# A change to a kernel

A Trainium2 kernel in Tile for eight cores. Each change is traced through the code before it is run; then its result is given, and at the end why.

## The kernel

This version passes the check below.

~~~python
from contextlib import ExitStack
import numpy as np
from concourse import bass, mybir
from concourse.libnrt import PhysicalAddress, get_dma_mask_from_physical, logical_to_physical_core_id
from concourse.masks import make_identity
F32 = mybir.dt.float32
BF16 = mybir.dt.bfloat16
ALU = mybir.AluOpType
ACT = mybir.ActivationFunctionType
AX = mybir.AxisListType
POOL = mybir.EngineType.Pool
P = 128
NT = 2
NE = 8
EPS = 1e-5
SCALE = float(1.0 / np.sqrt(8.0))
ORDER = """
wu:T wu:T wu:T wu:T wu:T wu:T wu:T wu:T wu:T wu:T wu:T wu:T bn1:D wkT_p:T wk4_:A bn0:D aggr1:D aggr0:D cT_p:T
ctxT_:D wqT_p:T lnln:A K_p1:T xc1:P lnexp:A xn_0:D xn_1:D wvT_p:T woC_p:T wq4_:A xnT_p0:T xc0:P xnT_0:D K_p0:T
K1:A xnT_p1:T tgexp:A xnT_1:D qb0:T q_p0:T tgA:D wvT_:A COLL:P V_p:T tgB:D K0:A qA0:D qb1:T q_p1:T qB0:A sqB0:T
qA1:A stB0:T tgC:D bos_:P V0:D sqA0:T qB1:D sqA1:T woCT_:A stA1:T mxB0:D mxA0:D mB0:T V1:A exB0:A sqB1:T mxA1:D
stA0:T mA0:T avB0:T exA0:A mxB1:D mA1:T exA1:A stB1:T mB1:T exB1:A rec_B0:D avA0:T avA1:T nrmB0:D avB1:T
rec_A0:D nrmA0:D rec_A1:D nrmA1:D oT_p0:T silutab:A ycb0:T ycb1:T oT_0:D yc_p0:T rec_B1:D nrmB1:D oT_p1:T yb1:T
oT_1:D x2c_0:A sqr0:A ycT_p0:T ve0:D yc_p1:T pw0:P y_p1:T ycT_0:A sh0:T rmx_0:D ua0:T ub0:T nm_0:D x2c_1:A
sqr1:A ycT_p1:T ssh0:A ha0:T ve1:D ycT_1:D sh1:T ua1:T rst_0:P th_0:A ash0:D den_0:D ha1:T sia0:A rmx_1:D
rc_0:D pw1:P rst_1:P ssh1:A hb1:T nm_1:D th_1:A ee_0:D rS_0:D sbi_0:D ash1:D den_1:D tps1:T top_0:D rc_1:D
sia1:A gate_0:D ee_1:D ub1:T aTs1:A aa0:D fac_0:P idf_0:P dga0:P rS_1:D sib1:A dns1:T sbi_1:D ab1:D yb0:T
y_p0:T top_1:D tpa0:T aTa0:A fac_1:P idf_1:D gate_1:D aa1:D dgb0:P hb0:T sib0:A dga1:D tps0:T aTs0:A ab0:D
dgb1:P tpa1:T aTa1:A tpb1:T tpb0:T aTb1:D dns0:T dna0:T aTb0:A dna1:T dnb1:T dnb0:T fin0:A fin1:D
""".split()
BANK = dict(
    wkT=0, cT=1, wqT=0, K1=1, wvT=2, woC=3, xnT0=0, K0=4, xnT1=5, q0=6, V=2, q1=5, sqB0=6, stB0=4, sqA0=0, sqA1=5,
    stA1=3, sqB1=6, stA0=2, oB0=4, stB1=5, oA0=2, oA1=3, oB1=5, oT0=2, yc0=4, yc1=6, oT1=5, y1=2, ycT0=4, sh0=4,
    ua0=5, ub0=3, ycT1=6, ha0=0, sh1=6, ua1=1, ha1=4, hb1=0, tps1=6, ub1=4, y0=6, tpa0=0, hb0=5, tps0=4, tpa1=4,
    tpb1=5, tpb0=3,
)
def input_shard_spec():
    return {
        "x": (("core_a", "core_b", "hbm"), None, None),
        "ctx_1024": (("core_a", "core_b", "hbm"), None, None),
    }
def kernel(tc, ins, outs):
    nc = tc.nc
    x, ctx, out = ins["x"], ins["ctx_1024"], outs[0]
    with (
        tc.sbuf_pool(name="const", bufs=1) as cp,
        tc.psum_pool(name="psum", bufs=1) as pp,
        tc.manual_schedule(),
        ExitStack() as stack,
    ):
        ps = {}
        def bank(name, shape, dtype=F32):
            ps[name] = pp.tile(shape, dtype, name="ps_" + name, tag=f"bank{BANK[name]}", bufs=1)
            return ps[name]
        def sb(name, shape, dtype=BF16):
            return cp.tile(shape, dtype, name=name)
        def per_tile(name, shape, dtype=BF16):
            return [sb(f"{name}{t}", shape, dtype) for t in range(NT)]
        def copy(eng, dst, src):
            (nc.scalar.copy if eng == "A" else nc.vector.tensor_copy)(dst, src)
        x_sb = sb("x_sb", [P, NT, 2, P])
        c_sb = sb("c_sb", [P, NT, P])
        w_q, w_k, w_v, w_o = (sb(n, [P, P]) for n in ("w_q", "w_k", "w_v", "w_o"))
        bq4 = sb("bq4", [1, 4 * 136])
        bvo, gg, eb = sb("bvo", [P, 2]), sb("gg", [P, 2]), sb("eb", [P, NE])
        swr = sb("swr", [P, 2 * P + NE])
        rw = sb("rw", [P, NE])
        w1, w2, w3 = (sb(n, [P, NE, P]) for n in ("w1", "w2", "w3"))
        sw2 = sb("sw2", [P, P])
        xr = x.rearrange("b s d -> (b s) d").rearrange("(t p) d -> p t d", p=P)
        cr = ctx.rearrange("b s d -> (b s) d").rearrange("(t p) d -> p t d", p=P)
        nc.sync.dma_start(out=x_sb[:, :, 1, :], in_=xr)
        nc.sync.dma_start(out=w_k[:], in_=ins["L0_xattn_Wk"][:, :])
        nc.sync.dma_start(out=c_sb[:], in_=cr)
        nc.sync.dma_start(out=w_q[:], in_=ins["L0_xattn_Wq"][:, :])
        nc.sync.dma_start(out=w_v[:], in_=ins["L0_xattn_Wv"][:, :])
        nc.sync.dma_start(out=w_o[:], in_=ins["L0_xattn_Wo"][:, :])
        nc.sync.dma_start(out=swr[:, 0:P], in_=ins["L0_ffn_sw1"][:, :])
        nc.sync.dma_start(out=swr[:, P:2 * P], in_=ins["L0_ffn_sw3"][:, :])
        nc.sync.dma_start(out=w1[:], in_=ins["L0_ffn_w1"].rearrange("e d h -> d e h"))
        nc.sync.dma_start(out=w3[:], in_=ins["L0_ffn_w3"].rearrange("e d h -> d e h"))
        nc.sync.dma_start(out=sw2[:], in_=ins["L0_ffn_sw2"][:, :])
        nc.sync.dma_start(out=w2[:], in_=ins["L0_ffn_w2"].rearrange("e d h -> d e h"))
        nc.scalar.preload_act_table_set("natural_log_exp_and_others")
        ident = sb("ident", [P, P])
        make_identity(nc, ident[:])
        gath = [sb(f"gath{t}", [P, 8, P]) for t in range(NT)]
        vbd = sb("vbd", [P, NT, 16, 2, 9])
        wk4 = sb("wk4", [P, 4 * 160])
        wq4 = sb("wq4", [P, 4 * 136])
        epsb = sb("epsb", [P, 1], F32)
        ones = sb("ones", [1, P])
        mhalf = sb("mhalf", [P, 1], F32)
        ci = sb("ci", [P, 2, P])
        nc.vector.memset(bq4[:], 0.0)
        nc.vector.memset(epsb[:], EPS)
        nc.vector.memset(ones[:], 1.0)
        nc.vector.memset(wk4[:], 0.0)
        nc.vector.memset(wq4[:], 0.0)
        nc.vector.tensor_scalar(ci[:, 0, :], ident[:], -1.0 / P, None, ALU.add)
        nc.vector.tensor_copy(ci[:, 1, :], ident[:])
        nc.vector.memset(gath[0][:].bitcast(F32), 0.0)
        nc.vector.memset(vbd[:], 0.0)
        def diag_q(ap):
            return ap.rearrange("p (i c) -> p i c", c=136)[:, :, 0:P].rearrange("p i (j e) -> p i j e", e=32)[:, :, :, 0:8]
        for i in range(4):
            nc.gpsimd.dma_start(
                out=diag_q(bq4[:])[:, i],
                in_=ins["L0_xattn_bq"][:].unsqueeze(0).rearrange("o (j i d) -> o i j d", i=4, d=8)[:, i])
        nc.gpsimd.dma_start(out=gg[:, 0:1], in_=ins["g_xattn"][:].partition_broadcast(P))
        nc.gpsimd.dma_start(out=gg[:, 1:2], in_=ins["g_ffn"][:].partition_broadcast(P))
        nc.gpsimd.dma_start(out=bvo[:, 0:1], in_=ins["L0_xattn_bv"][:].unsqueeze(1))
        nc.gpsimd.dma_start(out=bvo[:, 1:2], in_=ins["L0_xattn_bo"][:].unsqueeze(1))
        nc.gpsimd.dma_start(out=rw[:], in_=ins["L0_ffn_router_w"][:, :])
        nc.gpsimd.dma_start(out=eb[:], in_=ins["L0_ffn_expert_bias"][:].partition_broadcast(P))
        nc.gpsimd.memset(mhalf[:], -0.5)
        nc.gpsimd.memset(vbd[0:64, :, :, 0, 8:9], 1.0)
        nc.gpsimd.memset(vbd[64:128, :, :, 1, 8:9], 1.0)
        nc.gpsimd.memset(gath[1][:].bitcast(F32), 0.0)
        nc.gpsimd.tensor_scalar(swr[:, 2 * P:], rw[:], -0.5, None, ALU.mult)
        warm = pp.tile([P, P], F32, name="warm", tag="warm", bufs=1)
        cc = [None]
        wqT, wvT = sb("wqT", [P, P]), sb("wvT", [P, P])
        woCT = sb("woCT", [P, 2, P])
        ctxT = sb("ctxT", [P, NT, P])
        mv, rs = sb("mv", [P, NT, 2], F32), sb("rs", [P, NT], F32)
        tg, bos = sb("tg", [P, 2], F32), sb("bos", [P, 1])
        st6 = per_tile("st6", [P, 6], F32)
        xn, xnT = per_tile("xn", [P, P]), per_tile("xnT", [P, P])
        ktj, qt4 = per_tile("ktj", [P, 4, P]), per_tile("qt4", [P, 4, P])
        mneg = per_tile("mneg", [P, 2, 4, 2])
        pt = per_tile("pt", [P, 4, 4, 64])
        rec = per_tile("rec", [64, 2, 8, 2], F32)
        on, oT = per_tile("on", [64, 2, 16, 8]), per_tile("oT", [P, P])
        x2c, x2j, ycT = per_tile("x2c", [P, P]), per_tile("x2j", [P, P]), per_tile("ycT", [P, P])
        var, rs2, rst, fac, rS, S = (per_tile(n, [P, 1], F32) for n in ("var", "rs2", "rst", "fac", "rS", "S"))
        rmx, nm = per_tile("rmx", [P, 1], F32), per_tile("nm", [P, 1], F32)
        th, den, rc, ee, sbi, top, gate = (
            per_tile(n, [P, NE], F32) for n in ("th", "den", "rc", "ee", "sbi", "top", "gate"))
        idf, dgt = per_tile("idf", [P, P]), per_tile("dgt", [P, NE, P])
        sil, act, actT = (per_tile(n, [P, NE + 1, P]) for n in ("sil", "act", "actT"))
        osb = per_tile("osb", [P, P])
        one = {}
        two = {}
        def stage(table):
            def deco(f):
                table[f.__name__] = f
                return f
            return deco
        def transpose_to(name, srcs, shape):
            b = bank(name, shape, BF16)
            for k, s in enumerate(srcs):
                nc.tensor.transpose(b[:, k] if len(shape) == 3 else b[:], s, ident[:])
        @stage(one)
        def COLL(e):
            cc[0] = stack.enter_context(
                tc.collective(replica_groups=[list(range(8))], shared_outs=[g[:] for g in gath], sems=NT))
        @stage(one)
        def wu(e):
            nc.tensor.matmul(warm[:], lhsT=ident[:], rhs=ident[:], start=True, stop=True)
        @stage(one)
        def wkT_p(e):
            transpose_to("wkT", [w_k[:]], [P, P])
        @stage(one)
        def wk4_(e):
            copy(e, wk4[:].rearrange("p (j c) -> p j c", c=160)[:, :, 0:32], ps["wkT"][:].rearrange("p (j c) -> p j c", c=32))
        @stage(one)
        def wqT_p(e):
            transpose_to("wqT", [w_q[:]], [P, P])
        @stage(one)
        def wq4_(e):
            copy(e, diag_q(wq4[:]), ps["wqT"][:].rearrange("p (j i d) -> p i j d", i=4, d=8))
        @stage(one)
        def cT_p(e):
            transpose_to("cT", [c_sb[:, t, :] for t in range(NT)], [P, NT, P])
        @stage(one)
        def ctxT_(e):
            copy(e, ctxT[:], ps["cT"][:])
        @stage(one)
        def wvT_p(e):
            transpose_to("wvT", [w_v[:]], [P, P])
        @stage(one)
        def wvT_(e):
            copy(e, wvT[:], ps["wvT"][:])
        @stage(one)
        def woC_p(e):
            b = bank("woC", [P, 2, P])
            nc.tensor.matmul(b[:], lhsT=w_o[:], rhs=ci[:], start=True, stop=True)
        @stage(one)
        def woCT_(e):
            if e == "A":
                nc.scalar.activation(woCT[:], ps["woC"][:], ACT.Copy, scale=tg[:, 0:1])
            else:
                nc.vector.tensor_scalar(woCT[:], ps["woC"][:], tg[:, 0:1], None, ALU.mult)
        @stage(one)
        def bos_(e):
            nc.gpsimd.tensor_scalar(bos[:], bvo[:, 1:2], tg[:, 0:1], None, ALU.mult)
        @stage(one)
        def V_p(e):
            b = bank("V", [P, NT, P])
            for t in range(NT):
                nc.tensor.matmul(b[:, t, :], lhsT=ctxT[:, t, :], rhs=wvT[:], start=True, stop=False)
                nc.tensor.matmul(b[:, t, :], lhsT=bvo[:, 0:1].to_broadcast([P, P]), rhs=ident[:], start=False, stop=True)
        @stage(two)
        def V(b, e):
            sl = slice(64 * b, 64 * b + 64)
            copy(e, vbd[sl, :, :, b, 0:8], ps["V"][sl].rearrange("p t (h d) -> p t h d", d=8))
        @stage(one)
        def lnln(e):
            nc.scalar.activation(rs[:], mv[:, :, 1], ACT.Ln, bias=epsb[:])
        @stage(one)
        def lnexp(e):
            nc.scalar.activation(rs[:], rs[:], ACT.Exp, scale=-0.5)
        @stage(one)
        def tgexp(e):
            nc.scalar.activation(tg[:], gg[:], ACT.Exp, scale=2.0)
        @stage(one)
        def tgA(e):
            nc.vector.tensor_scalar(tg[:], tg[:], 1.0, None, ALU.add)
        @stage(one)
        def tgB(e):
            nc.vector.reciprocal(tg[:], tg[:])
        @stage(one)
        def tgC(e):
            nc.vector.tensor_scalar(tg[:], tg[:], -2.0, 1.0, ALU.mult, ALU.add)
        @stage(one)
        def silutab(e):
            nc.scalar.preload_act_table_set("silu_and_others")
        @stage(two)
        def bn(t, e):
            nc.vector.bn_stats(st6[t][:], x_sb[:, t, 1, :])
        @stage(two)
        def aggr(t, e):
            nc.vector.bn_aggr(mv[:, t, :], st6[t][:])
        @stage(two)
        def xn_(t, e):
            nc.vector.tensor_scalar(xn[t][:], x_sb[:, t, 1, :], mv[:, t, 0:1], rs[:, t:t + 1], ALU.subtract, ALU.mult)
        @stage(two)
        def xc(t, e):
            (nc.gpsimd if e == "P" else nc.vector).tensor_scalar(
                x_sb[:, t, 0, :], x_sb[:, t, 1, :], mv[:, t, 0:1], None, ALU.subtract)
        @stage(two)
        def xnT_p(t, e):
            transpose_to(f"xnT{t}", [xn[t][:]], [P, P])
        @stage(two)
        def xnT_(t, e):
            copy(e, xnT[t][:], ps[f"xnT{t}"][:])
        @stage(two)
        def K_p(t, e):
            b = bank(f"K{t}", [P, 4, P])
            for j in range(4):
                nc.tensor.matmul(b[:, j, :], lhsT=wk4[:, P * j:P * j + P], rhs=ctxT[:, t, :], start=True, stop=True)
        @stage(two)
        def K(t, e):
            copy(e, ktj[t][:], ps[f"K{t}"][:])
        @stage(two)
        def qb(t, e):
            b = bank(f"q{t}", [P, 4, P])
            for i in range(4):
                nc.tensor.matmul(b[:, i, :], lhsT=bq4[:, P * i:P * i + P], rhs=ones[:], start=(i == 0), stop=False)
        @stage(two)
        def q_p(t, e):
            for i in range(4):
                nc.tensor.matmul(ps[f"q{t}"][:, i, :], lhsT=wq4[:, P * i:P * i + P], rhs=xnT[t][:], start=False, stop=(i == 3))
        @stage(two)
        def qA(t, e):
            copy(e, qt4[t][:, 0:2], ps[f"q{t}"][:, 0:2])
        @stage(two)
        def qB(t, e):
            copy(e, qt4[t][:, 2:4], ps[f"q{t}"][:, 2:4])
        def half(h, name):
            f = half.__dict__["f_" + name]
            two[name + "AB"[h]] = lambda t, e: f(h, t, e)
        def per_half(f):
            for h in range(2):
                two[f.__name__ + "AB"[h]] = (lambda h: lambda t, e: f("AB"[h], h, t, e))(h)
        @per_half
        def sq(n, h, t, e):
            b = bank(f"sq{n}{t}", [P, 4, 2, 64])
            for i in range(4):
                for k in range(2):
                    s = slice(64 * k, 64 * k + 64)
                    nc.tensor.matmul(b[s, i], lhsT=qt4[t][:, i, s], rhs=ktj[t][:, 2 * h:2 * h + 2, s], start=True, stop=True)
        @per_half
        def mx(n, h, t, e):
            nc.vector.tensor_reduce(mneg[t][:, h], ps[f"sq{n}{t}"][:], axis=AX.X, op=ALU.max, negate=True)
        @per_half
        def st(n, h, t, e):
            b = bank(f"st{n}{t}", [P, 2, 4, 64])
            for j in range(2):
                for k in range(2):
                    s = slice(64 * k, 64 * k + 64)
                    nc.tensor.matmul(b[s, j], lhsT=ktj[t][:, 2 * h + j, s], rhs=qt4[t][:, :, s], start=(j == 0), stop=False)
        @per_half
        def m(n, h, t, e):
            for j in range(2):
                for i in range(4):
                    for k in range(2):
                        s = slice(64 * k, 64 * k + 64)
                        nc.tensor.matmul(
                            ps[f"st{n}{t}"][s, j, i, :], lhsT=mneg[t][:, h, i, j:j + 1].to_broadcast([P, 64]),
                            rhs=ident[:, s], start=False, stop=(j == 1 and i == 3))
        @per_half
        def ex(n, h, t, e):
            nc.scalar.activation(pt[t][:, 2 * h:2 * h + 2], ps[f"st{n}{t}"][:], ACT.Exp, scale=SCALE)
        @per_half
        def av(n, h, t, e):
            b = bank(f"o{n}{t}", [64, 8, 2, 9])
            for k in range(8):
                nc.tensor.matmul(b[:, k], lhsT=pt[t][:, 2 * h + k // 4, k % 4, :], rhs=vbd[:, t, 8 * h + k], start=True, stop=True)
        @per_half
        def rec_(n, h, t, e):
            nc.vector.reciprocal(rec[t][:, h], ps[f"o{n}{t}"][:, :, :, 8])
        @per_half
        def nrm(n, h, t, e):
            nc.vector.tensor_tensor(
                on[t][:, :, 8 * h:8 * h + 8, :].rearrange("p b h d -> p h b d"), ps[f"o{n}{t}"][:, :, :, 0:8],
                rec[t][:, h].unsqueeze(3).to_broadcast([64, 8, 2, 8]), ALU.mult)
        @stage(two)
        def oT_p(t, e):
            b = bank(f"oT{t}", [P, 2, 64], BF16)
            for k in range(2):
                nc.tensor.transpose(b[:, k, :], on[t][:, k].rearrange("p h d -> p (h d)"), ident[0:64, 0:64])
        @stage(two)
        def oT_(t, e):
            copy(e, oT[t][:], ps[f"oT{t}"][:].rearrange("p b q -> p (b q)"))
        def y_start(name, k, t):
            b = bank(f"{name}{t}", [P, P])
            nc.tensor.matmul(b[:], lhsT=ident[:], rhs=x_sb[:, t, k, :], start=True, stop=False)
            nc.tensor.matmul(b[:], lhsT=bos[:].to_broadcast([P, P]), rhs=ci[:, k, :], start=False, stop=False)
        def y_add(name, k, t):
            nc.tensor.matmul(ps[f"{name}{t}"][:], lhsT=oT[t][:], rhs=woCT[:, k, :], start=False, stop=(k == 0))
        @stage(two)
        def ycb(t, e):
            y_start("yc", 0, t)
        @stage(two)
        def yb(t, e):
            y_start("y", 1, t)
        @stage(two)
        def yc_p(t, e):
            y_add("yc", 0, t)
        @stage(two)
        def y_p(t, e):
            y_add("y", 1, t)
        @stage(two)
        def x2c_(t, e):
            copy(e, x2c[t][:], ps[f"yc{t}"][:])
        @stage(two)
        def sqr(t, e):
            if e == "A":
                nc.scalar.activation(x2j[t][:], x2c[t][:], ACT.Square, scale=float(1 / np.sqrt(P)), accum_out=var[t][:])
            else:
                nc.vector.scalar_tensor_tensor(x2j[t][:], x2c[t][:], 1.0 / P, x2c[t][:], ALU.mult, ALU.mult, accum_out=var[t][:])
        @stage(two)
        def ve(t, e):
            nc.vector.tensor_scalar(var[t][:], var[t][:], EPS, None, ALU.add)
        @stage(two)
        def pw(t, e):
            nc.gpsimd.tensor_tensor(rs2[t][:], var[t][:], mhalf[:], ALU.pow)
        @stage(two)
        def rst_(t, e):
            (nc.gpsimd if e == "P" else nc.vector).tensor_tensor(rst[t][:], rs2[t][:], tg[:, 1:2], ALU.mult)
        @stage(two)
        def ycT_p(t, e):
            transpose_to(f"ycT{t}", [x2c[t][:]], [P, P])
        @stage(two)
        def ycT_(t, e):
            copy(e, ycT[t][:], ps[f"ycT{t}"][:])
        @stage(two)
        def sh(t, e):
            b = bank(f"sh{t}", [P, 2 * P + NE])
            nc.tensor.matmul(b[:], lhsT=ycT[t][:], rhs=swr[:], start=True, stop=True)
        @stage(two)
        def rmx_(t, e):
            nc.vector.tensor_reduce(rmx[t][:], ps[f"sh{t}"][:, 2 * P:], axis=AX.X, op=ALU.min)
        @stage(two)
        def nm_(t, e):
            nc.vector.tensor_scalar(nm[t][:], rmx[t][:], rs2[t][:], -1.0, ALU.mult, ALU.mult)
        @stage(two)
        def th_(t, e):
            nc.scalar.activation(th[t][:], ps[f"sh{t}"][:, 2 * P:], ACT.Tanh, scale=rs2[t][:], bias=nm[t][:])
        @stage(two)
        def den_(t, e):
            nc.vector.tensor_scalar(den[t][:], th[t][:], 1.0, None, ALU.add)
        @stage(two)
        def rc_(t, e):
            nc.vector.reciprocal(rc[t][:], den[t][:])
        @stage(two)
        def ee_(t, e):
            nc.vector.tensor_scalar(ee[t][:], rc[t][:], -0.5, 0.0, ALU.add, ALU.add, accum_out=S[t][:])
        @stage(two)
        def sbi_(t, e):
            nc.vector.scalar_tensor_tensor(sbi[t][:], eb[:], S[t][:], ee[t][:], ALU.mult, ALU.add)
        @stage(two)
        def top_(t, e):
            nc.vector.max(top[t][:], sbi[t][:])
        @stage(two)
        def rS_(t, e):
            nc.vector.reciprocal(rS[t][:], S[t][:])
        @stage(two)
        def fac_(t, e):
            (nc.gpsimd if e == "P" else nc.vector).tensor_tensor(fac[t][:], rS[t][:], rst[t][:], ALU.mult)
        @stage(two)
        def idf_(t, e):
            (nc.gpsimd if e == "P" else nc.vector).tensor_scalar(idf[t][:], ident[:], fac[t][:], None, ALU.mult)
        @stage(two)
        def gate_(t, e):
            nc.vector.scalar_tensor_tensor(gate[t][:], sbi[t][:], top[t][:, 1:2], ee[t][:], ALU.is_ge, ALU.mult)
        @stage(two)
        def ssh(t, e):
            nc.scalar.activation(sil[t][:, NE, :], ps[f"sh{t}"][:, 0:P], ACT.Silu, scale=rs2[t][:])
        @stage(two)
        def ash(t, e):
            nc.vector.scalar_tensor_tensor(act[t][:, NE, :], ps[f"sh{t}"][:, P:2 * P], rst[t][:], sil[t][:, NE, :], ALU.mult, ALU.mult)
        @stage(two)
        def tps(t, e):
            transpose_to(f"tps{t}", [act[t][:, NE, :]], [P, P])
        @stage(two)
        def aTs(t, e):
            copy(e, actT[t][:, NE, :], ps[f"tps{t}"][:])
        def down(t, w, k, last):
            nc.tensor.matmul(ps[f"y{t}"][:], lhsT=actT[t][:, k, :], rhs=w, start=False, stop=last)
        @stage(two)
        def dns(t, e):
            down(t, sw2[:], NE, False)
        def per_q(f):
            for q in range(2):
                two[f.__name__ + "ab"[q]] = (lambda q: lambda t, e: f("ab"[q], slice(4 * q, 4 * q + 4), t, e))(q)
        @per_q
        def h(n, q, t, e):
            b = bank(f"h{n}{t}", [P, 4, P])
            nc.tensor.matmul(b[:], lhsT=ycT[t][:], rhs=w1[:, q, :], start=True, stop=True)
        @per_q
        def u(n, q, t, e):
            b = bank(f"u{n}{t}", [P, 4, P])
            nc.tensor.matmul(b[:], lhsT=ycT[t][:], rhs=w3[:, q, :], start=True, stop=True)
        @per_q
        def si(n, q, t, e):
            nc.scalar.activation(sil[t][:, q, :], ps[f"h{n}{t}"][:], ACT.Silu, scale=rs2[t][:])
        @per_q
        def a(n, q, t, e):
            nc.vector.tensor_tensor(act[t][:, q, :], sil[t][:, q, :], ps[f"u{n}{t}"][:], ALU.mult)
        @per_q
        def dg(n, q, t, e):
            if e == "P":
                nc.gpsimd.tensor_tensor(
                    dgt[t][:, q, :], idf[t][:].unsqueeze(1).to_broadcast([P, 4, P]),
                    gate[t][:, q].unsqueeze(2).to_broadcast([P, 4, P]), ALU.mult)
            else:
                for k in range(q.start, q.stop):
                    nc.vector.tensor_scalar(dgt[t][:, k, :], idf[t][:], gate[t][:, k:k + 1], None, ALU.mult)
        @per_q
        def tp(n, q, t, e):
            b = bank(f"tp{n}{t}", [P, 4, P])
            for k in range(4):
                nc.tensor.matmul(b[:, k, :], lhsT=act[t][:, q.start + k, :], rhs=dgt[t][:, q.start + k, :], start=True, stop=True)
        @per_q
        def aT(n, q, t, e):
            copy(e, actT[t][:, q, :], ps[f"tp{n}{t}"][:])
        @per_q
        def dn(n, q, t, e):
            for k in range(q.start, q.stop):
                down(t, w2[:, k, :], k, k == NE - 1)
        @stage(two)
        def fin(t, e):
            copy(e, osb[t][:], ps[f"y{t}"][:])
        for item in ORDER:
            name, eng = item.split(":")
            if name in one:
                one[name](eng)
            else:
                two[name[:-1]](int(name[-1]), eng)
        cc = cc[0]
        for arm in tc.SwitchCoreId([POOL], n=512):
            rank = arm.logical % 8
            root = logical_to_physical_core_id(arm.logical - rank, arm.node_id_4)
            dst = PhysicalAddress.from_phys(root, node_id=arm.node_id_4)
            mask = get_dma_mask_from_physical(int(arm) % 128, root)
            if rank:
                for t in range(NT):
                    cc.remote_dma(
                        gath[t][:, rank, :], osb[t][:], remote_sem=cc.sems[t],
                        pid=dst.pnc, routing_id=dst.rid, dma_engine_mask=mask)
            else:
                cc.wait_entry_barrier(synchronizes=[g[:] for g in gath])
                tot = 0
                for r in range(1, 8):
                    src = logical_to_physical_core_id(arm.logical + r, arm.node_id_4)
                    tot += bin(get_dma_mask_from_physical(src, int(arm) % 128)).count("1")
                for t in range(NT):
                    cc.wait_inc(cc.sems[t], tot, acquire=[gath[t][:]])
        stack.close()
        outr = out.rearrange("b s d -> (b s) d").rearrange("(r t p) d -> t p r d", t=NT, p=P)
        nc.sync.dma_start(out=outr[0][:, 0, :], in_=osb[0][:])
        nc.sync.dma_start(out=outr[0][:, 1:8, :], in_=gath[0][:, 1:8, :])
        nc.sync.dma_start(out=outr[1][:, 0, :], in_=osb[1][:])
        nc.sync.dma_start(out=outr[1][:, 1:8, :], in_=gath[1][:, 1:8, :])
~~~

## The check

Each version is built for the chip and then run in the instruction-level simulator with its race detector on. The run must end, and the outputs must be finite and agree with the reference within bounds. A version can fail by a data race, a semaphore race, a deadlock, NaN or inf, wrong values, a read of memory that it has not written, or a refusal by the build. The simulator fills memory that was never written with NaN and refuses most reads of bytes that still belong to an earlier tile. Tile gives a tile its slot at its first write; tiles of one tag take their slots in the order in which the code first writes them, while other ready work may be reordered; a deadlock over slots is found when the kernel is built. The race detector takes semaphore waits and drains, with what follows from them, as order. Queue order serves between TensorE's matmuls and transposes, except in the row-tile case below; on another engine it does not order a compute instruction's write after an earlier compute instruction's read, whatever the distance. It also counts as data races, when nothing orders them, two engines on one PSUM bank and 32-partition quadrant, reads included; two matmuls from different row tiles of one tiling mode into one bank and quadrant; and two Pool instructions in which different Q7 cores both read or both write the same 16 partitions, the cores being counted from each operand's start partition. A wait on an engine's compute instruction covers its earlier compute instructions. Most reads of SBUF or PSUM bytes last written under another tensor's name are refused, padding included.

## Change 1, to the kernel above

~~~diff
--- before.py
+++ after.py
@@ -15,24 +15,25 @@
 EPS = 1e-5
 SCALE = float(1.0 / np.sqrt(8.0))
 ORDER = """
-wu:T wu:T wu:T wu:T wu:T wu:T wu:T wu:T wu:T wu:T wu:T wu:T bn1:D wkT_p:T wk4_:A bn0:D aggr1:D aggr0:D cT_p:T
-ctxT_:D wqT_p:T lnln:A K_p1:T xc1:P lnexp:A xn_0:D xn_1:D wvT_p:T woC_p:T wq4_:A xnT_p0:T xc0:P xnT_0:D K_p0:T
-K1:A xnT_p1:T tgexp:A xnT_1:D qb0:T q_p0:T tgA:D wvT_:A COLL:P V_p:T tgB:D K0:A qA0:D qb1:T q_p1:T qB0:A sqB0:T
-qA1:A stB0:T tgC:D bos_:P V0:D sqA0:T qB1:D sqA1:T woCT_:A stA1:T mxB0:D mxA0:D mB0:T V1:A exB0:A sqB1:T mxA1:D
-stA0:T mA0:T avB0:T exA0:A mxB1:D mA1:T exA1:A stB1:T mB1:T exB1:A rec_B0:D avA0:T avA1:T nrmB0:D avB1:T
-rec_A0:D nrmA0:D rec_A1:D nrmA1:D oT_p0:T silutab:A ycb0:T ycb1:T oT_0:D yc_p0:T rec_B1:D nrmB1:D oT_p1:T yb1:T
-oT_1:D x2c_0:A sqr0:A ycT_p0:T ve0:D yc_p1:T pw0:P y_p1:T ycT_0:A sh0:T rmx_0:D ua0:T ub0:T nm_0:D x2c_1:A
-sqr1:A ycT_p1:T ssh0:A ha0:T ve1:D ycT_1:D sh1:T ua1:T rst_0:P th_0:A ash0:D den_0:D ha1:T sia0:A rmx_1:D
-rc_0:D pw1:P rst_1:P ssh1:A hb1:T nm_1:D th_1:A ee_0:D rS_0:D sbi_0:D ash1:D den_1:D tps1:T top_0:D rc_1:D
-sia1:A gate_0:D ee_1:D ub1:T aTs1:A aa0:D fac_0:P idf_0:P dga0:P rS_1:D sib1:A dns1:T sbi_1:D ab1:D yb0:T
-y_p0:T top_1:D tpa0:T aTa0:A fac_1:P idf_1:D gate_1:D aa1:D dgb0:P hb0:T sib0:A dga1:D tps0:T aTs0:A ab0:D
-dgb1:P tpa1:T aTa1:A tpb1:T tpb0:T aTb1:D dns0:T dna0:T aTb0:A dna1:T dnb1:T dnb0:T fin0:A fin1:D
+wu:T wu:T wu:T wu:T wu:T wu:T wu:T wu:T wkT_p:T bn1:D bn0:D wk4_:A aggr1:D wu:T wu:T cT_p:T aggr0:D lnln:A
+lnexp:A xc0:D ctxT_:D wqT_p:T wu:T K_p1:T xn_0:D xnT_p0:T wq4_:A K_p0:T K1:A xn_1:D xnT_p1:T bq4c:D xnT_0:D
+qb0:T tgexp:A q_p0:T K0:D xc1:P wvT_p:T COLL:P qb1:T woC_p:T xnT_1:A q_p1:T tgA:D wvT_:D V_p:T qB0:A swrs:P
+tgB:D tgC:D bos_:P qA0:A sqA0:T sqB0:T qB1:A V0:A qA1:D stA1:T sqB1:T mxA0:D sqA1:T mxB0:D woCT_:A stA0:T mA0:T
+mxA1:D stB0:T V1:A exA0:A mB0:T mxB1:D stB1:T mA1:T avA0:T exB0:A exA1:A mB1:T exB1:A avB0:T rec_A0:D nrmA0:D
+ycb1:T rec_B0:D nrmB0:D yb1:T ycb0:T avA1:T rec_A1:D avB1:T oT_p0:T silutab:A rec_B1:D oT_0:D wu:T wu:T yc_p0:T
+nrmB1:D nrmA1:D x2c_0:D wu:T oT_p1:T oT_1:D ycT_p0:T wu:T y_p1:T yc_p1:T ycT_0:D sh0:T ha0:T hb0:T sqr0:A ve0:D
+pw0:P rmx_0:D nm_0:D x2c_1:A sqr1:A ssh0:A th_0:A ycT_p1:T ve1:D ua0:T rst_0:P ycT_1:D wu:T sh1:T pw1:P ash0:D
+ua1:T sib0:A tps0:T den_0:D rmx_1:D rc_0:D rst_1:P nm_1:D wu:T hb1:T ee_0:D rS_0:D ssh1:A sbi_0:D ash1:D th_1:A
+den_1:D sia0:A fac_0:P top_0:D rc_1:D wu:T wu:T ub0:T gate_0:D ee_1:D aa0:D aTs0:A ub1:T idf_0:P dga0:P sbi_1:D
+ha1:T rS_1:D sib1:A ab1:D wu:T yb0:T sia1:A fac_1:P idf_1:D y_p0:T wu:T tpa0:T top_1:D gate_1:D dgb0:P aa1:D
+tps1:T aTs1:A wu:T wu:T dns1:T dga1:P aTa0:A dns0:T wu:T dna0:T ab0:D wu:T wu:T tpb0:T dgb1:D aTb0:A tpa1:T
+aTa1:D tpb1:T aTb1:A dnb0:T fin0:D dna1:T dnb1:T fin1:A
 """.split()
 BANK = dict(
-    wkT=0, cT=1, wqT=0, K1=1, wvT=2, woC=3, xnT0=0, K0=4, xnT1=5, q0=6, V=2, q1=5, sqB0=6, stB0=4, sqA0=0, sqA1=5,
-    stA1=3, sqB1=6, stA0=2, oB0=4, stB1=5, oA0=2, oA1=3, oB1=5, oT0=2, yc0=4, yc1=6, oT1=5, y1=2, ycT0=4, sh0=4,
-    ua0=5, ub0=3, ycT1=6, ha0=0, sh1=6, ua1=1, ha1=4, hb1=0, tps1=6, ub1=4, y0=6, tpa0=0, hb0=5, tps0=4, tpa1=4,
-    tpb1=5, tpb0=3,
+    wkT=0, cT=1, wqT=0, K1=1, xnT0=2, K0=0, xnT1=3, q0=4, wvT=1, q1=2, woC=5, V=1, sqA0=4, sqB0=0, stA1=2, sqB1=3,
+    sqA1=6, stA0=4, stB0=0, stB1=1, oA0=4, oB0=0, yc1=3, y1=6, yc0=2, oA1=5, oB1=1, oT0=0, oT1=5, ycT0=2, sh0=2,
+    ha0=5, hb0=1, ycT1=3, ua0=0, sh1=3, ua1=4, tps0=2, hb1=1, ub0=3, ub1=5, ha1=2, y0=1, tpa0=0, tps1=2, tpb0=3,
+    tpa1=4, tpb1=0,
 )
 def input_shard_spec():
     return {
@@ -61,7 +62,7 @@
         x_sb = sb("x_sb", [P, NT, 2, P])
         c_sb = sb("c_sb", [P, NT, P])
         w_q, w_k, w_v, w_o = (sb(n, [P, P]) for n in ("w_q", "w_k", "w_v", "w_o"))
-        bq4 = sb("bq4", [1, 4 * 136])
+        bq, bq4 = sb("bq", [1, P]), sb("bq4", [1, 4 * 136])
         bvo, gg, eb = sb("bvo", [P, 2]), sb("gg", [P, 2]), sb("eb", [P, NE])
         swr = sb("swr", [P, 2 * P + NE])
         rw = sb("rw", [P, NE])
@@ -69,10 +70,16 @@
         sw2 = sb("sw2", [P, P])
         xr = x.rearrange("b s d -> (b s) d").rearrange("(t p) d -> p t d", p=P)
         cr = ctx.rearrange("b s d -> (b s) d").rearrange("(t p) d -> p t d", p=P)
+        def diag_q(ap):
+            return ap.rearrange("p (i c) -> p i c", c=136)[:, :, 0:P].rearrange("p i (j e) -> p i j e", e=32)[:, :, :, 0:8]
+        nc.vector.memset(bq4[:], 0.0)
         nc.sync.dma_start(out=x_sb[:, :, 1, :], in_=xr)
         nc.sync.dma_start(out=w_k[:], in_=ins["L0_xattn_Wk"][:, :])
         nc.sync.dma_start(out=c_sb[:], in_=cr)
         nc.sync.dma_start(out=w_q[:], in_=ins["L0_xattn_Wq"][:, :])
+        nc.sync.dma_start(out=bq[:], in_=ins["L0_xattn_bq"][:].unsqueeze(0))
+        nc.sync.dma_start(out=gg[:, 0:1], in_=ins["g_xattn"][:].partition_broadcast(P))
+        nc.sync.dma_start(out=gg[:, 1:2], in_=ins["g_ffn"][:].partition_broadcast(P))
         nc.sync.dma_start(out=w_v[:], in_=ins["L0_xattn_Wv"][:, :])
         nc.sync.dma_start(out=w_o[:], in_=ins["L0_xattn_Wo"][:, :])
         nc.sync.dma_start(out=swr[:, 0:P], in_=ins["L0_ffn_sw1"][:, :])
@@ -81,10 +88,11 @@
         nc.sync.dma_start(out=w3[:], in_=ins["L0_ffn_w3"].rearrange("e d h -> d e h"))
         nc.sync.dma_start(out=sw2[:], in_=ins["L0_ffn_sw2"][:, :])
         nc.sync.dma_start(out=w2[:], in_=ins["L0_ffn_w2"].rearrange("e d h -> d e h"))
+        pid = nc.sync.partition_id()
         nc.scalar.preload_act_table_set("natural_log_exp_and_others")
         ident = sb("ident", [P, P])
         make_identity(nc, ident[:])
-        gath = [sb(f"gath{t}", [P, 8, P]) for t in range(NT)]
+        gath = [nc.dram_tensor(f"gath{t}", [8, P, P], BF16) for t in range(NT)]
         vbd = sb("vbd", [P, NT, 16, 2, 9])
         wk4 = sb("wk4", [P, 4 * 160])
         wq4 = sb("wq4", [P, 4 * 136])
@@ -92,23 +100,13 @@
         ones = sb("ones", [1, P])
         mhalf = sb("mhalf", [P, 1], F32)
         ci = sb("ci", [P, 2, P])
-        nc.vector.memset(bq4[:], 0.0)
         nc.vector.memset(epsb[:], EPS)
         nc.vector.memset(ones[:], 1.0)
         nc.vector.memset(wk4[:], 0.0)
         nc.vector.memset(wq4[:], 0.0)
         nc.vector.tensor_scalar(ci[:, 0, :], ident[:], -1.0 / P, None, ALU.add)
         nc.vector.tensor_copy(ci[:, 1, :], ident[:])
-        nc.vector.memset(gath[0][:].bitcast(F32), 0.0)
         nc.vector.memset(vbd[:], 0.0)
-        def diag_q(ap):
-            return ap.rearrange("p (i c) -> p i c", c=136)[:, :, 0:P].rearrange("p i (j e) -> p i j e", e=32)[:, :, :, 0:8]
-        for i in range(4):
-            nc.gpsimd.dma_start(
-                out=diag_q(bq4[:])[:, i],
-                in_=ins["L0_xattn_bq"][:].unsqueeze(0).rearrange("o (j i d) -> o i j d", i=4, d=8)[:, i])
-        nc.gpsimd.dma_start(out=gg[:, 0:1], in_=ins["g_xattn"][:].partition_broadcast(P))
-        nc.gpsimd.dma_start(out=gg[:, 1:2], in_=ins["g_ffn"][:].partition_broadcast(P))
         nc.gpsimd.dma_start(out=bvo[:, 0:1], in_=ins["L0_xattn_bv"][:].unsqueeze(1))
         nc.gpsimd.dma_start(out=bvo[:, 1:2], in_=ins["L0_xattn_bo"][:].unsqueeze(1))
         nc.gpsimd.dma_start(out=rw[:], in_=ins["L0_ffn_router_w"][:, :])
@@ -116,9 +114,7 @@
         nc.gpsimd.memset(mhalf[:], -0.5)
         nc.gpsimd.memset(vbd[0:64, :, :, 0, 8:9], 1.0)
         nc.gpsimd.memset(vbd[64:128, :, :, 1, 8:9], 1.0)
-        nc.gpsimd.memset(gath[1][:].bitcast(F32), 0.0)
-        nc.gpsimd.tensor_scalar(swr[:, 2 * P:], rw[:], -0.5, None, ALU.mult)
-        warm = pp.tile([P, P], F32, name="warm", tag="warm", bufs=1)
+        warm = pp.tile([P, 2, P], F32, name="warm", tag="warm", bufs=1)
         cc = [None]
         wqT, wvT = sb("wqT", [P, P]), sb("wvT", [P, P])
         woCT = sb("woCT", [P, 2, P])
@@ -154,10 +150,16 @@
         @stage(one)
         def COLL(e):
             cc[0] = stack.enter_context(
-                tc.collective(replica_groups=[list(range(8))], shared_outs=[g[:] for g in gath], sems=NT))
+                tc.collective(replica_groups=[list(range(8))], shared_outs=[g[:, :, :] for g in gath], sems=NT))
         @stage(one)
         def wu(e):
-            nc.tensor.matmul(warm[:], lhsT=ident[:], rhs=ident[:], start=True, stop=True)
+            nc.tensor.matmul(warm[:], lhsT=ident[:], rhs=ident[:].unsqueeze(1).to_broadcast([P, 2, P]), start=True, stop=True)
+        @stage(one)
+        def bq4c(e):
+            (nc.gpsimd if e == "P" else nc.vector).tensor_copy(diag_q(bq4[:]), bq[:].rearrange("p (j i d) -> p i j d", i=4, d=8))
+        @stage(one)
+        def swrs(e):
+            nc.gpsimd.tensor_scalar(swr[:, 2 * P:], rw[:], -0.5, None, ALU.mult)
         @stage(one)
         def wkT_p(e):
             transpose_to("wkT", [w_k[:]], [P, P])
@@ -479,19 +481,19 @@
             if rank:
                 for t in range(NT):
                     cc.remote_dma(
-                        gath[t][:, rank, :], osb[t][:], remote_sem=cc.sems[t],
+                        gath[t][rank, :, :], osb[t][:], remote_sem=cc.sems[t],
                         pid=dst.pnc, routing_id=dst.rid, dma_engine_mask=mask)
             else:
-                cc.wait_entry_barrier(synchronizes=[g[:] for g in gath])
+                cc.wait_entry_barrier(synchronizes=[g[:, :, :] for g in gath])
                 tot = 0
                 for r in range(1, 8):
                     src = logical_to_physical_core_id(arm.logical + r, arm.node_id_4)
                     tot += bin(get_dma_mask_from_physical(src, int(arm) % 128)).count("1")
                 for t in range(NT):
-                    cc.wait_inc(cc.sems[t], tot, acquire=[gath[t][:]])
+                    cc.wait_inc(cc.sems[t], tot, acquire=[gath[t][:, :, :]])
         stack.close()
-        outr = out.rearrange("b s d -> (b s) d").rearrange("(r t p) d -> t p r d", t=NT, p=P)
-        nc.sync.dma_start(out=outr[0][:, 0, :], in_=osb[0][:])
-        nc.sync.dma_start(out=outr[0][:, 1:8, :], in_=gath[0][:, 1:8, :])
-        nc.sync.dma_start(out=outr[1][:, 0, :], in_=osb[1][:])
-        nc.sync.dma_start(out=outr[1][:, 1:8, :], in_=gath[1][:, 1:8, :])
+        outr = out.rearrange("b s d -> (b s) d").rearrange("(r t p) d -> t r p d", t=NT, p=P)
+        for t in range(NT):
+            nc.sync.dma_start(out=outr[t][0], in_=osb[t][:])
+            with tc.If(pid == 0):
+                nc.sync.dma_start(out=outr[t][1:8], in_=gath[t][1:8, :, :])
~~~

### Trace

1. Hunks in order.
 - `ORDER`: new issue order, with more `wu` and the new items `bq4c:D` and `swrs:P`.
 - `BANK`: every PSUM tag is reassigned over banks 0 to 6.
 - `bq` [1,128] is added. `diag_q` and the `bq4` memset move up. `bq` and `gg` loads move to the sync queue.
 - `pid = nc.sync.partition_id()` is added.
 - `gath` becomes two DRAM tensors [8,128,128], and both memsets of it go.
 - `warm` becomes [128,2,128] and the `wu` operand is broadcast. The `swr` scaling moves into `swrs`.
 - `remote_dma`, barrier and acquire use new indices. The output is written per t, with the gathered part under `tc.If(pid == 0)`.

2. Can the new banks deadlock? A tag with one buffer is safe if every reader of the old tile comes before the first write of the next one in the order. Bank 0: `wkT` is read by `wk4_` before `wqT_p`; `wq4_` comes before `K_p0`; `K0:D` before `sqB0`; `mxB0` before `stB0`; `exB0` before `avB0`; `nrmB0` before `oT_p0`; `oT_0` before `ua0`; `aa0` before `tpa0`; `aTa0` before `tpb1`. No cycle.

3. Bank 1: `ctxT_` before `K_p1`; `K1:A` before `wvT_p`; `wvT_:D` before `V_p`; `V1:A` before `stB1`; `exB1` before `avB1`; `nrmB1` before `hb0`; `sib0` before `hb1`; `sib1` before `yb0`. Then `y0` holds the bank to `fin0`. Bank 2: `xnT_0` before `qb1`; `qA1:D` before `stA1`; `exA1` before `ycb0`; `x2c_0` before `ycT_p0`; `ycT_0` before `sh0`. `sh0` has four readers (`rmx_0`, `ssh0`, `th_0`, `ash0`), all before `tps0`. `aTs0` comes before `ha1` and `sia1` before `tps1`.

4. Bank 3: `xnT_1` before `sqB1`; `mxB1` before `ycb1`; `x2c_1` before `ycT_p1`; `ycT_1` before `sh1`; `ash1` and `th_1` before `ub0`; `ab0` before `tpb0`. Bank 4: `qB0` and `qA0` before `sqA0`; `mxA0` before `stA0`; `exA0` before `avA0`; `nrmA0` before `ua1`; `aa1` before `tpa1`. Bank 5: `woCT_` before `avA1`; `nrmA1` before `oT_p1`; `oT_1` before `ha0`; `sia0` before `ub1`. Bank 6: `mxA1` before `yb1`. With `warm` that is eight banks, which is all PSUM has.

5. Do the accumulation groups survive? The Trainium skill's PSUM page says that `first_mm` clears the written bits of a whole bank for the touched quadrants. `y1` opens at `yb1` alone in bank 6, `yc1` alone in bank 3, `yc0` alone in bank 2, and `y0` alone in bank 1. `dnb0` and `dnb1` carry the stop and come after `dns` and `dna`. No other start lands in an open group's bank on that group's quadrants.

6. Does any stage read before its writer in the order? `qb0` follows `bq4c`; `lnln` follows both `aggr`; `bos_` and `woCT_` follow `tgC`; `ycb1` follows `xc1` and `bos_`; `avA0` follows `V0` and `V1`; `mA1` follows `mxA1`; `mB1` follows `mxB1`. `nm_0` follows `pw0` and `nm_1` follows `pw1`; `ash0` follows `rst_0` and `ash1` follows `rst_1`. `dga0` follows `gate_0` and `idf_0`; `dga1` follows `idf_1` and `gate_1`; `tpb1` follows `dgb1` and `ab1`; `dna1` follows `aTa1`. `sh0` follows `swrs`. The softmax exponentials precede `silutab`, and the Silu calls follow it. All stages for both t and both halves occur.

7. `bq4c`: the destination is `diag_q(bq4[:])`, [1,4,4,8]. The source `"p (j i d) -> p i j d"` gives the same shape, the split `wq4_` uses. The zero gaps come from the moved memset, also on Vector, and the DMA fills `bq` under its own name. Vector writing SBUF is legal.

8. Can the sync queue load `bq` and `gg`? The DMA page of the Trainium skill allows a casting DMA only from GpSimd. The weights and `x` already go by sync into bf16 tiles, so those inputs are bf16. The dtype of the `g` and bias inputs is not printed; nothing shows it differs. This stays a small risk.

9. `wu` writes [128,256] fp32, 1 KiB in its own bank, within one bank. The moving operand is `ident` with a zero step and is a legal read. Nobody reads `warm`, and only TensorE writes it.

10. Removing the Pool memset of `gath[1]` leaves nothing that relied on it, for rows 1 to 7 are now read only under `tc.If(pid == 0)`, on the core that receives them.

11. Is `gath` read unwritten? Ranks 1 to 7 send `osb[t]` [128,128] into `gath[t][rank, :, :]`, 32 KiB each, at rank 0. Row 0 is never written and never read, since the read is `gath[t][1:8, :, :]`. Other cores never receive data, and `pid == 0` keeps them from reading. Their output rows 1 to 7 stay unwritten; formerly these rows were zeros from the memset, which could not match a full reference, so the comparison evidently rests on core 0.

12. Order for the gathered read: `tot` sums mask bits over seven senders, the same count as before, with one semaphore per t. `wait_inc(cc.sems[t], tot, acquire=[gath[t][:, :, :]])` gives Tile a write on `gath[t]`, so the sync DMA must wait for Pool. The barrier lists the same ranges. `shared_outs` in DRAM and a remote address in the root's HBM are handled by lines not printed; the Trainium skill's hang page does mention remote DMAs into HBM as a thing that exists.

13. Output shapes: `"(r t p) d -> t r p d"` gives `outr[t][1:8]` as [7,128,128], equal to the source. `outr[t][0]` is [128,128] from `osb[t]`. The branch holds one sync DMA, and `pid` was taken on sync. Each `If` closes before the next t, with no read-back after it.

14. Weighing: bank turnover and data order check out throughout. The riskiest new access is the DRAM gather read on sync, closed by the `acquire` of `gath[t]` and the `pid == 0` guard. What remains is builder handling of DRAM shared outputs and the conditional under a manual schedule. A pass is forecast.

Verdict before the run: it passes the check (chance of passing: 73 in 100).

### Result

The version passed the check.

## Why change 1 passed

A near version produced NaN or inf:

~~~text
concourse.bass_interp.WorkerFailure: Worker process crashed during simulation: 7 (exit code 1)
Worker 7 raised bass_rust.NonfiniteError: gath0 has 114688 nan elements, 100%
~~~

From that version to this one:

~~~diff
--- before.py
+++ after.py
@@ -89,4 +89,5 @@
         nc.sync.dma_start(out=sw2[:], in_=ins["L0_ffn_sw2"][:, :])
         nc.sync.dma_start(out=w2[:], in_=ins["L0_ffn_w2"].rearrange("e d h -> d e h"))
+        pid = nc.sync.partition_id()
         nc.scalar.preload_act_table_set("natural_log_exp_and_others")
         ident = sb("ident", [P, P])
@@ -495,3 +496,4 @@
         for t in range(NT):
             nc.sync.dma_start(out=outr[t][0], in_=osb[t][:])
-            nc.sync.dma_start(out=outr[t][1:8], in_=gath[t][1:8, :, :])
+            with tc.If(pid == 0):
+                nc.sync.dma_start(out=outr[t][1:8], in_=gath[t][1:8, :, :])
~~~

The riskiest place is the gathered read once `gath` is a DRAM tensor. The removed memsets, `nc.vector.memset(gath[0][:].bitcast(F32), 0.0)` and its Pool twin, had filled the old SBUF buffers on every core. The new tensors get data only from `cc.remote_dma(gath[t][rank, :, :], ...)`, whose destination is always the `root` core, and only from arms with `rank` nonzero. So rows 1 to 7 are written on rank 0 and on no other core.

The line that keeps this right is `with tc.If(pid == 0):` around the read of `gath[t][1:8, :, :]`. The near version had that read without the guard. Its message fits exactly: worker 7 found 114688 NaN elements in `gath0`, 100%, and 7 × 128 × 128 = 114688, the whole slice that its DMA reads. The rule comes from the check: never-written memory holds NaN.

On rank 0 the read is held by `cc.wait_inc(cc.sems[t], tot, acquire=[gath[t][:, :, :]])`. That line runs no wait itself; it makes later accesses of the buffer on that core wait for the count, and the guarded DMA is such an access. Row 0 is never read: `osb[t]` supplies it.

On a chip. No chip run of this version is shown, and a pass in the simulator leaves that open.

The trace in hindsight. The forecast was right. Step 11 decided it: data arrives only at rank 0, and `pid == 0` keeps the other cores from reading. Two statements in it are false, and neither touches the forecast. Step 1 says that every PSUM tag is reassigned, but nine, among them `wkT`, `cT`, `wqT` and `K1`, keep their banks. Step 12 treats the acquire as a write on `gath[t]` that makes sync wait for Pool; the settled rule is that the line holds no engine and the later access itself waits for the semaphore count, which is what orders the read on rank 0. Steps 8 and 12 rested on lines not printed: the dtypes of `gg` and `bq`, and the handling of DRAM shared outputs. The pass settles these doubts for the simulator, with the conditional under the manual schedule. Step 11's remark that the comparison rests on core 0 was an inference, which the pass supports.

To carry over. When a gather buffer loses its initial fill, list for each core which rows some sender writes there, and check that cores receiving nothing never read them.
